# A change to a kernel

A Trainium2 kernel in raw Bass. Each change is traced through the code before it is run; then its result is given, and at the end why.

## The inputs

The reference program's inputs, by name, type and shape:

~~~text
L0_attn_x: float32 [16, 512, 256]
L0_attn_qkv_w: float32 [256, 768]
L0_attn_qkv_b: float32 [768]
L0_attn_rq_w: float32 [256, 64]
L0_attn_rq_b: float32 [64]
L0_attn_rkv_w: float32 [256, 128]
L0_attn_rkv_b: float32 [128]
L0_attn_rout_w: float32 [64, 256]
L0_attn_rout_b: float32 [256]
L0_attn_out_w: float32 [256, 256]
L0_attn_out_b: float32 [256]
L0_attn_gl_w: float32 [16, 1]
L0_attn_gr_w: float32 [16, 1]
L0_ffn_gate_w: float32 [8, 256]
L0_ffn_w_gate: float32 [8, 256, 352]
L0_ffn_w_up: float32 [8, 256, 352]
L0_ffn_w_down: float32 [8, 352, 256]
L0_ffn_sw_gate: float32 [256, 704]
L0_ffn_sw_up: float32 [256, 704]
L0_ffn_sw_down: float32 [704, 256]
~~~

## The kernel

This version passes the check below. Parts that the changes do not touch are left out, as marked.

~~~python
import concourse.bass as bass
from concourse import mybir
from contextlib import ExitStack
from math import prod
class Steps:
    def __init__(self, sem, per, before=0):
        self.sem, self.per, self.before, self.at, self.done = sem, per, before, 0, None
    def begin(self, seq):
        self.seq, self.at = seq, 0
    def next(self):
        self.at += 1
        return self.sem, self.before + self.seq * self.per + self.at
# ... lines 13 to 52 left out
        self.where = {name: (b, k) for b, names in enumerate(uses) for k, name in enumerate(names)}
    def bank(self, name):
        return self.where[name][0]
    def full(self, name):
        return self.fulls[self.bank(name)]
    def free(self, name):
        return self.frees[self.bank(name)]
    def present(self, n, b, upto=None):
        return sum(0 <= n - self.stage[name] < self.seqs for name in self.uses[b][:upto])
    def count(self, seq, name, past):
        b, k = self.where[name]
        n = seq + self.stage[name]
        return sum(self.present(r, b) for r in range(n)) + self.present(n, b, k + past)
    def drained(self, seq, name):
        return self.free(name), self.count(seq, name, 0)
    def read(self, seq, name):
        return self.free(name), self.count(seq, name, 1)
    def filled(self, seq, name):
        return self.full(name), self.count(seq, name, 1)
def sandwich_kernel(nc, x, qkv_w, qkv_b, rq_w, rq_b, rkv_w, rkv_b, rout_w, rout_b, out_w, out_b, gl_w, gr_w,
                    gate_w, w_gate, w_up, w_down, sw_gate, sw_up, sw_down, out):
    f32, f32r, i32 = mybir.dt.float32, mybir.dt.float32r, mybir.dt.int32
    ALU, ACT, AX = mybir.AluOpType, mybir.ActivationFunctionType, mybir.AxisListType
    P = 128
    SEQS, S, D = x.shape
    T = S // P
    C = D // P
    HEADS, HD = 16, D // 16
    G, HG = 4, 4
    PAD = P // HG
    WIN = 2 * P
    LAT, LH = 64, 4
    LC = S // LAT
    DA = D + HEADS
    E, F = w_gate.shape[0], w_gate.shape[2]
    FS = sw_gate.shape[1]
    SCALE = HD ** -0.5
    HALVES, PER_HALF = 2, HEADS // 2
    PAIR = P // 2
# ... lines 92 to 98 stand in the diff
    SETUP_STEPS, NORM_STEPS, TAIL_STEPS, RESIDUAL_STEPS = 20, 2, 5, 4
    ROUTE_STEPS, END_STEPS, WEIGHT_STEPS, LAST_STEPS = 20, 25, 15, 17
    xn2_dram = nc.dram_tensor("xn2_scratch", (SEQS, S, D), f32, kind="Internal").ap()
    with ExitStack() as ctx:
        def sem(name):
            return ctx.enter_context(nc.semaphore(name))
        SB = ctx.enter_context(nc.psum_tensor("bank01", [P, 2, 512], f32))
        KB = ctx.enter_context(nc.psum_tensor("bank23", [P, 2, 512], f32))
        banks = [t[:, k, :] for t in (SB, KB) for k in range(2)]
        psum = banks + [ctx.enter_context(nc.psum_tensor(f"bank{b}", [P, 512], f32)) for b in range(4, 8)]
        ident = ctx.enter_context(nc.sbuf_tensor("ident", [P, P], f32))
        HALF = SEQS // 2
        TILES = SEQS * T
        REGION = SEQS * S + P
        BLOCKS = 2 * TILES + E - 1
        NBLK = BLOCKS + 1
        FCS = -(-FS // P)
        FCE = -(-F // P)
        fs = [min(P, FS - n * P) for n in range(FCS)]
        fe = [min(P, F - n * P) for n in range(FCE)]
        TOP_SCALE, TOP_EPS = 2.5, 1e-20
        CHUNKS = E * C
        R = 4
        assert NBLK % 2 == 0 and CHUNKS == SEQS
        phase = ExitStack()
        def sb(name, shape, dt=f32):
            return phase.enter_context(nc.sbuf_tensor(name, shape, dt))
        def words(*tiles):
            return sum(-(-prod(tile.shape[1:]) // 8) * 8 for tile in tiles)
        def reserve(name, size):
            return sb(name, [P, size])
        ws_h = sb("ws_h", [P, C, 2 * FS], f32r)
        oh_all = sb("oh_all", [P, 2, TILES, E])
        pos_all = sb("pos_all", [P, TILES, 2], i32)
        index_all = sb("index_all", [P, TILES, 2], i32)
        ws_l = sb("ws_l", [P, C, 2 * FS], f32r)
        table = sb("table", [1, 2, NBLK], i32)
        lg_all = sb("lg_all", [P, TILES, E])
        weight = sb("weight", [P, 2, TILES])
# ... lines 138 to 160 left out
        before = sb("before", [P, P])
# ... lines 162 to 216 left out
        with attention:
# ... lines 218 to 222 left out
            prob = sb("prob", [P, SLOTS, HG, WIN])
# ... lines 224 to 256 left out
            row_max = sb("row_max", [P, G, HG, T])
            maxT = sb("maxT", [HG * T, G, P], f32r)
            pvT = sb("pvT", [P, G, S])
# ... lines 260 to 286 left out
            spare = prob[:, 0:2, :, :].rearrange("p u h q -> p (u h q)")
# ... lines 288 to 297 left out
            max_placed = [sem(f"max_placed{g}") for g in range(G)]
# ... lines 299 to 320 left out
            FB = [psum[6], psum[7], psum[5]]
            PV = psum[4]
            def live(i):
                return 0 <= i < SEQS
            def at(i, n):
                return i == n
            units = [(g, b) for g in range(G) for b in range(T)]
            score_full, score_merged, score_free = sem("score_full"), sem("score_merged"), sem("score_free")
            MERGED = G * (T - 1)
            keyed = Banks([[f"T{u}{hp}" for u in range(UNITS)] for hp in range(2)], [sem("keyed_full0"), sem("keyed_full1")],
                          [sem("keyed_free0"), sem("keyed_free1")])
# ... lines 332 to 354 left out
            for par in range(2):
                row = par * PAIR + TERMS
                for buf in range(2):
                    loads.append((kS[row:row + 1, buf, :, :].bitcast(f32), ones.unsqueeze(1).to_broadcast([1, HEADS // 2, S])))
# ... lines 359 to 488 left out
            def rows_copy(act, kind, m):
# ... lines 490 to 493 left out
                elif m > 0:
# ... lines 495 to 589 left out
            def shared_high_part(act, n):
# ... lines 591 to 593 left out
                if n == 2 * C:
                    act.wait_ge(prob_used, UNITS * SEQS)
                nc.scalar.activation(hi, full, ACT.Copy).then_inc(shared_high, 1)
            def shared_low_part(dve, n):
                full, hi, lo = shared_pieces[n]
                if n == 0:
                    dve.wait_ge(prob_used, UNITS * SEQS)
# ... lines 601 to 631 left out
            def _(sp):
                sp.wait_ge(zeroed, 2)
                with nc.allow_non_contiguous_dma(reason="512 biases, once"):
                    for dst, src in loads:
                        sp.dma_start(dst, src).then_inc(weights_in, 16)
# ... lines 637 to 641 left out
                def spread_heads(i, buf, half):
                    if half == 0 and i > 1:
                        for hp in range(2):
                            sp.wait_ge(*keyed.all_filled(i - 1, f"T0{hp}"))
                    tiles = slice(half * HEADS // 4, (half + 1) * HEADS // 4)
                    for j, name, dst, high, low in ((1, "k", kS, (0, 2), 1), (0, "q", qS, (0, 1), 2)):
                        sp.wait_ge((qh_ready, kh_ready)[j], HALVES * i + half + 1)
                        for term in high:
                            for par in range(2):
                                r = par * PAIR + term * HD
                                sp.dma_start(dst[r:r + HD, buf, tiles, :].bitcast(f32),
                                             qk_h[par:P:2, j, :].bitcast(f32)).then_inc(spread[half], 16)
                        sp.wait_ge(*front.read(i, f"{name}{half}"))
                        for par in range(2):
                            r = par * PAIR + low * HD
                            sp.dma_start(dst[r:r + HD, buf, tiles, :].bitcast(f32),
# ... lines 658 to 667 left out
                def body(i, buf):
                    if live(i + 2):
                        load_x(i + 2)
                    if live(i + 1):
                        spread_heads(i + 1, 1 - buf, 0)
                    if live(i - 2):
                        store_x1(i - 2)
                    if live(i + 1):
                        spread_heads(i + 1, 1 - buf, 1)
# ... lines 677 to 684 left out
                for full, src in shared_loads[:2 * C]:
                    sp.dma_start(full, src).then_inc(piece_in[0], 16)
# ... lines 687 to 690 left out
                sp.wait_ge(prob_used, UNITS * SEQS)
                load_rows(sp, "b", 0)
                load_rows(sp, "a", 0)
                for full, src in shared_loads[2 * C:]:
                    sp.dma_start(full, src).then_inc(piece_in[1], 16)
# ... lines 696 to 701 left out
            def _(pool_):
                e = nc.gpsimd
                for tile in (x_res, bqk, brq, brk, latT, rv_mask, wrout, v_sb, rkD, ident):
                    e.memset(tile[:], 0.0)
                e.memset(power[:, :], -0.5)
                e.memset(mask_f, 0.0).then_inc(zeroed, 1)
                pool_.wait_ge(zeroed, 1)
                parts = [latT[LAT:LAT + 1, :]]
                for hp in range(2):
                    parts.append(rv_mask[0:LAT, hp, 32 * hp:32 * hp + HD])
                    parts.append(rv_mask[LAT:P, hp, 32 * hp + HD:32 * hp + 2 * HD])
                for n, part in enumerate(parts):
                    e.memset(part, 1.0).then_inc(zeroed, 1)
                    pool_.wait_ge(zeroed, n + 2)
                e.memset(v_sb[:, :, :, :, HD + 1:HD + 2], 1.0)
                e.memset(rqT[:, :], 1.0)
                e.memset(from_prev[:, :], 1.0)
                e.memset(rk_mask[:, :, :], 1.0).then_inc(consts, 1)
                pool_.wait_ge(consts, 1)
                e.affine_select(out=ident[:, :], in_=ident[:, :], compare_op=ALU.not_equal, fill=1.0, base=0,
                                pattern=[[-1, P]], channel_multiplier=1)
                e.affine_select(out=from_prev[:, :], in_=from_prev[:, :], compare_op=ALU.is_ge, fill=0.0,
                                base=0, pattern=[[1, P]], channel_multiplier=-1)
                e.affine_select(out=mask_f, in_=mask_f, compare_op=ALU.is_ge, fill=NEG,
                                base=0, pattern=[[-P - 1, P]], channel_multiplier=P)
                e.affine_select(out=rkD[:, :, :], in_=rkD[:, :, :], compare_op=ALU.is_gt, fill=NEG,
                                base=-LAT, pattern=[[0, LH], [-1, LAT]], channel_multiplier=1)
                e.affine_select(out=rqT[:, :], in_=rqT[:, :], compare_op=ALU.is_ge, fill=0.0,
                                base=LAT * LC, pattern=[[1, S]], channel_multiplier=-LC)
                e.affine_select(out=rk_mask[:, :, :], in_=rk_mask[:, :, :], compare_op=ALU.is_ge, fill=0.0,
                                base=0, pattern=[[-HD, LH], [0, LAT]], channel_multiplier=1).then_inc(consts, 1)
                pool_.wait_ge(consts, 2)
                e.affine_select(out=rqT[:, :], in_=rqT[:, :], compare_op=ALU.is_ge, fill=0.0,
                                base=LC - 1 - LAT * LC, pattern=[[-1, S]], channel_multiplier=LC)
                e.affine_select(out=rk_mask[:, :, :], in_=rk_mask[:, :, :], compare_op=ALU.is_ge, fill=0.0,
                                base=HD - 1, pattern=[[HD, LH], [0, LAT]], channel_multiplier=-1).then_inc(consts, 1)
                def inverse_root(k, i):
                    pool_.wait_ge(var_ready[k], i + 1)
                    e.tensor_tensor(rstd[:, k, :], var[:, k, :], power[:, :], ALU.pow).then_inc(rstd_ready[k], 1)
                def select(i, u):
                    b = u % T
                    for hp in range(2):
                        pool_.wait_ge(*keyed.read(i, f"T{u}{hp}"))
                    own = prob[:, u % SLOTS, :, 0:P]
                    op = e.affine_select(out=own, in_=own, compare_op=ALU.is_gt, fill=0.0, base=0,
                                         pattern=[[0, HG], [1, P]], channel_multiplier=-1)
                    if b < T - 1:
                        after = prob[:, u % SLOTS, :, P:WIN]
                        op = e.affine_select(out=after, in_=after, compare_op=ALU.is_gt, fill=0.0, base=0,
                                             pattern=[[0, HG], [-P, P]], channel_multiplier=P + 1)
                    op.then_inc(prob_ready, 1)
                def weigh_latents(i, n):
                    if n == 0:
                        pool_.wait_ge(lat_inverse, i + 1)
                    part = lat[:, 2 * n:2 * n + 2, :, :].rearrange("p t h l -> p (t h) l")
                    r = lat_s[:, 2, 2 * n:2 * n + 2, :].rearrange("p t h -> p (t h)")
                    e.tensor_tensor(part, part, r.unsqueeze(2).to_broadcast([P, 2 * LH, LAT]), ALU.mult).then_inc(lat_ready, 1)
                def latent_keys(i):
                    pool_.wait_ge(*front.read(i, "rkv"))
                    if i > 0:
                        pool_.wait_ge(*front.filled(i - 1, "ls1"))
                    e.tensor_tensor(rkD[0:LAT, :, :], rk_mask[0:LAT, :, :], rk_t[0:LAT, :].unsqueeze(1).to_broadcast([LAT, LH, LAT]),
                                    ALU.mult).then_inc(keys_ready, 1)
                def latent_values(i):
                    if i > 0:
                        pool_.wait_ge(*front.filled(i - 1, "lo"))
                    e.tensor_tensor(rvD[:, :, :], rv_mask[:, :, :], rv_t[:, :].unsqueeze(1).to_broadcast([P, 2, LAT]),
                                    ALU.mult).then_inc(values_ready, 1)
                def weigh_remote(i, p):
                    if p == 0:
                        pool_.wait_ge(gate_known, i + 1)
                    ts = slice(2 * p, 2 * p + 2)
                    remote = rem[:, ts, 0:D].rearrange("p t (n d) -> p t n d", d=HD)
                    e.tensor_tensor(remote, remote, gate_s[:, 0, ts, :].unsqueeze(3).to_broadcast([P, 2, HEADS, HD]), ALU.mult
                                    ).then_inc(remote_weighed, 1)
                def mix(i, p):
                    pool_.wait_ge(gated, 2 * i + p + 1)
                    pool_.wait_ge(remote_weighed, 2 * i + p + 1)
                    both = rem[:, 2 * p:2 * p + 2, 0:D]
                    e.tensor_tensor(both.rearrange("p t (n d) -> p t n d", d=HD), loc[:, 2 * p:2 * p + 2, :, 0:HD],
                                    both.rearrange("p t (n d) -> p t n d", d=HD), ALU.add).then_inc(mixed_ready, 1)
                def constants():
                    pool_.wait_ge(prob_used, UNITS * SEQS)
                    e.memset(member[:, :], 0.0)
                    e.memset(all_ones[:, :], 1.0)
                    e.memset(before[:, :], 1.0).then_inc(ffn_zeroed, 1)
                    pool_.wait_ge(ffn_zeroed, 1)
                    e.affine_select(out=before[:, :], in_=before[:, :], compare_op=ALU.is_gt, fill=0.0, base=0,
                                    pattern=[[1, P]], channel_multiplier=-1)
                    e.iota(iota_i[:, 0, :], pattern=[[REGION, E + 1]], base=0, channel_multiplier=1)
# ... lines 792 to 794 left out
                def body(i, buf):
                    prev, nxt = i - 1, i + 1
                    before, after = i - 2, i + 2
                    for u in range(UNITS):
# ... lines 799 to 804 left out
                        if u == 4 and live(after):
                            inverse_root(0, after)
# ... lines 807 to 815 left out
                            mix(prev, u - 11)
                        if u == 12 and live(nxt):
                            latent_values(nxt)
                for i in range(-2, SEQS + 2):
                    body(i, i % 2)
            @block.scalar
            def _(act):
                e = nc.scalar
                def minus_max(i, buf, g):
                    act.wait_ge(*front.filled(i, f"m{g}"))
                    act.wait_ge(max_placed[g], 16 * i)
                    e.activation(maxT[:, g, :], FB[front.bank(f"m{g}")][0:HG * T, 0:P], ACT.Copy,
                                 scale=-1.0).then_inc(front.free(f"m{g}"), 1)
                    act.wait_ge(*front.read(i, f"m{g}"))
                    act.dma_start(qS[TERMS:P:PAIR, buf, 2 * g:2 * g + 2, :].bitcast(f32), maxT[:, g, :].bitcast(f32)).then_inc(max_placed[g], 16)
                def normed(k, i, tile, ts):
                    act.wait_ge(shift_known[k // 2], i + 1)
                    if k == 2:
                        act.wait_ge(stored, 32 * i + 16)
                    for t in ts:
                        op = e.activation(tile[:, t, :], tile[:, t, :], ACT.Identity, scale=rstd[:, k, t:t + 1],
                                          bias=shift[:, k // 2, t:t + 1])
                    if ts[-1] == T - 1:
                        op.then_inc((xn_ready, xn2_ready)[k // 2], 1)
                def turned_x(i):
                    if i > 0:
                        act.wait_ge(*front.filled(i - 1, "q1"))
                    for c in range(C):
                        act.wait_ge(*front.filled(i, f"xT{c}"))
                        e.activation(xT_h[:, c, :], FB[front.bank(f"xT{c}")][:, :], ACT.Identity).then_inc(xTh_ready, 1)
                def pooled(i):
                    act.wait_ge(pool_done, i + 1)
                    if i > 0:
                        act.wait_ge(*front.filled(i - 1, "rkv"))
                    e.activation(pool2[:, :, :, :], pool[:, :, :].unsqueeze(2).to_broadcast([P, C, 2, LAT]), ACT.Copy,
                                 scale=1.0 / LC).then_inc(pool_ready, 1)
                def exps(i, u):
                    w = WIN if u % T < T - 1 else P
                    act.wait_ge(prob_used, max(UNITS * i + u - SLOTS + 1, 0))
                    for hp in range(2):
                        act.wait_ge(*keyed.filled(i, f"T{u}{hp}"))
                        src = KB[:, hp, :].rearrange("p (h q) -> p h q", h=2)
                        e.activation(prob[:, u % SLOTS, 2 * hp:2 * hp + 2, 0:w], src[:, :, 0:w], ACT.Exp,
                                     scale=SCALE).then_inc(keyed.frees[hp], 1)
                def keep_pv(i, g):
                    act.wait_ge(prob_used, UNITS * i + T * (g + 1))
                    if i > 0:
                        act.wait_ge(*front.filled(i - 1, "a3"))
                    e.activation(pvT[:, g, :], PV[:, :], ACT.Copy).then_inc(pv_read, 1)
                def head_high(i, j, half):
                    name = "qk"[j] + str(half)
                    act.wait_ge(*front.filled(i, name))
                    act.wait_ge(spread[1 - half], SPREAD * (i + half))
                    e.activation(qk_h[:, j, :], FB[front.bank(name)][:, :], ACT.Identity,
                                 bias=bqk[:, j, half:half + 1]).then_inc((qh_ready, kh_ready)[j], 1)
                def values(i, buf, t):
                    name = f"v{t}"
                    act.wait_ge(*front.filled(i, name))
                    e.activation(v_sb[:, buf, t, :, 0:VC], FB[front.bank(name)][:, 0:DA].rearrange("p (h w) -> p h w", w=VC),
                                 ACT.Copy).then_inc(front.free(name), 1)
                def keep_local(i, t):
                    act.wait_ge(*front.filled(i, f"a{t}"))
                    act.wait_ge(mixed_ready, 2 * i)
                    e.activation(loc[:, t, :, :], FB[front.bank(f"a{t}")][:, :].rearrange("p (n w) -> p n w", w=PAD)[:, :, 0:HD + 2],
                                 ACT.Copy).then_inc(front.free(f"a{t}"), 1)
                def keep_remote(i, t):
                    act.wait_ge(*front.filled(i, f"r{t}"))
                    act.wait_ge(mixed_ready, 2 * i)
                    if i > 0:
                        act.wait_ge(*front.filled(i - 1, "mix1"))
                    e.activation(rem[:, t, :], FB[front.bank(f"r{t}")][:, 0:DA], ACT.Copy).then_inc(front.free(f"r{t}"), 1)
                def gate_exp(i):
                    act.wait_ge(z_ready, i + 1)
                    e.activation(gate_s[:, 3, :, :], gate_s[:, 2, :, :], ACT.Exp, scale=-1.0).then_inc(sig_exp, 1)
                def mix_high(i, p):
                    name = f"mix{p}"
                    act.wait_ge(*front.filled(i, name))
                    if i > 0:
                        act.wait_ge(*front.filled(i - 1, f"out{p}"))
                    e.activation(mixT_h[:, 2 * p:2 * p + 2, :, :].rearrange("p u c n -> p (u c n)"), FB[front.bank(name)][:, :],
                                 ACT.Copy).then_inc(mixTh_ready, 1)
                def keep_att(i, p):
                    name = f"out{p}"
                    act.wait_ge(*front.filled(i, name))
                    act.wait_ge(x1_ready, i)
# ... lines 901 to 915 left out
                def latent_exp(i):
                    for n in range(2):
                        act.wait_ge(*front.read(i, f"ls{n}"))
                    e.activation(lat[:, :, :, :], lat[:, :, :, :], ACT.Exp, scale=SCALE).then_inc(lat_exp, 1)
                def turned_latents(i):
                    for hp in range(2):
                        act.wait_ge(*front.filled(i, f"lT{hp}"))
                    for hp in range(2):
                        e.activation(latpT[:, hp, :], FB[front.bank(f"lT{hp}")][:, :],
                                     ACT.Copy).then_inc(front.free(f"lT{hp}"), 1)
# ... lines 926 to 931 left out
                def body(i, buf):
                    prev, nxt = i - 1, i + 1
                    before, after = i - 2, i + 2
                    for u in range(UNITS):
                        if u == 0 and live(before):
                            keep_att(before, 1)
                        if u == 3 and live(prev):
                            keep_pv(prev, G - 1)
# ... lines 940 to 948 left out
                        if u == 1:
                            if live(nxt):
                                head_high(nxt, 0, 0)
                            if live(i):
                                minus_max(i, buf, 1)
                                latent_exp(i)
                        if u == 2 and live(nxt):
                            values(nxt, 1 - buf, 0)
                            latent_keys_values(nxt)
                        if u == 3 and live(nxt):
                            values(nxt, 1 - buf, 1)
                            values(nxt, 1 - buf, 2)
                        if u == 4:
# ... lines 962 to 964 left out
                            if live(nxt):
                                values(nxt, 1 - buf, 3)
                        if u == 5:
                            if live(i):
                                minus_max(i, buf, 2)
# ... lines 970 to 994 left out
                        if u == 9:
                            if live(i):
                                minus_max(i, buf, 3)
                        if 6 <= u < 6 + T and live(after):
                            normed(0, after, x_in, (u - 6,))
                        if u == 10 and live(i):
                            turned_latents(i)
                        if u == 11 and live(after):
                            turned_x(after)
# ... lines 1004 to 1010 left out
                        if u == 13:
                            if live(prev):
                                mix_high(prev, 1)
                            if live(nxt):
                                minus_max(nxt, 1 - buf, 0)
                            if live(before):
                                normed(2, before, x_res, (2, 3))
                        if u == 14 and live(after):
                            pooled(after)
# ... lines 1020 to 1034 left out
            def _(dve):
# ... lines 1036 to 1100 left out
                def maxima(i, u):
                    g, b = units[u]
                    own, prev = (SB[:, :, :].rearrange("p a (t w) -> p (a t) w", t=2)[:, :, k * P:(k + 1) * P] for k in (1, 0))
                    if b == 0:
                        dve.wait_ge(score_full, UNITS * i + u + 1)
                    else:
                        dve.wait_ge(score_full, UNITS * i + u + 1)
                        e.copy_predicated(out=own, mask=from_prev[:, :].bitcast(i32).unsqueeze(1).to_broadcast([P, HG, P]), data=prev
                                          ).then_inc(score_merged, 1)
                        dve.wait_ge(score_merged, MERGED * i + g * (T - 1) + b)
                    e.tensor_reduce(row_max[:, g, :, b], own, AX.X, ALU.max).then_inc(score_free, 1)
# ... lines 1112 to 1136 left out
                def xT_low(i, c):
                    src = FB[front.bank(f"xT{c}")]
# ... lines 1139 to 1141 left out
                    op = e.tensor_reduce(pool[:, c, :], src[:, :].rearrange("p (l k) -> p l k", k=LC), AX.X, ALU.add)
                    if c == C - 1:
                        op.then_inc(pool_done, 1)
                    e.tensor_tensor(xT_l[:, c, :], src[:, :], xT_h[:, c, :].bitcast(f32), ALU.subtract
# ... lines 1146 to 1208 left out
                def body(i, buf):
                    prev, nxt = i - 1, i + 1
                    before, after = i - 2, i + 2
                    for u in range(UNITS):
                        if u + AHEAD < UNITS:
                            if live(i):
                                maxima(i, u + AHEAD)
                        elif live(nxt):
                            maxima(nxt, u + AHEAD - UNITS)
# ... lines 1218 to 1224 left out
                        if u == 2:
                            if live(nxt):
                                head_low(nxt, 0, 0)
                            if live(after):
                                norm_stats(after, (0, 1, 2, 3))
# ... lines 1230 to 1233 left out
                        if u == 3:
                            if live(after):
                                norm_scale(after)
# ... lines 1237 to 1240 left out
                        if u == 5:
                            if live(i):
                                latents_inverse()
                            if live(after):
                                shifts(0, after)
# ... lines 1246 to 1269 left out
                        if u in (11, 12) and live(after):
                            xT_low(after, u - 11)
# ... lines 1272 to 1304 left out
            def _(pe):
# ... lines 1306 to 1310 left out
                def window(i, buf, u):
                    g, b = units[u]
                    if b == 0 and g % 2 == 0:
                        pe.wait_ge(spread[g // 2], SPREAD * (i + 1))
                    pe.wait_ge(score_free, UNITS * i + u)
                    if b == 0:
                        for par in range(2):
                            own = SB[:, par, :].rearrange("p (t w) -> p t w", t=2)[:, :, P:WIN]
                            e.matmul(own, ident_r[:, :], mask_first[:, :].unsqueeze(1).to_broadcast([P, 2, P]),
                                     start=True, stop=False, skip_group_check=True)
                    lo, w = (P, P) if b == 0 else (0, WIN)
                    k0 = max(b - 1, 0) * P
                    for hh in range(2):
                        for par in range(2):
                            rows, tile = slice(par * PAIR, par * PAIR + TERMS), 2 * g + hh
                            op = e.matmul(SB[:, par, hh * WIN + lo:(hh + 1) * WIN], qS[rows, buf, tile, b * P:(b + 1) * P],
                                          kS[rows, buf, tile, k0:k0 + w], start=(b > 0), stop=True, skip_group_check=True)
                    op.then_inc(score_full, 1)
                def turn_max(i, g):
                    name = f"m{g}"
                    pe.wait_ge(score_free, UNITS * i + (g + 1) * T)
                    pe.wait_ge(*front.drained(i, name))
                    e.matmul(FB[front.bank(name)][0:HG * T, 0:P], row_max[:, g, :, :].rearrange("p h b -> p (h b)"), ident[:, :],
                             start=True, stop=True, is_transpose=True).then_inc(front.full(name), 1)
                def keyed_scores(i, buf, u):
                    g, b = units[u]
                    w = WIN if b < T - 1 else P
                    if b == 0:
                        pe.wait_ge(max_placed[g], 16 * (i + 1))
                    for par in range(2):
                        pe.wait_ge(*keyed.drained(i, f"T{u}{par}"))
                    for hh in range(2):
                        for par in range(2):
                            rows, tile = slice(par * PAIR, par * PAIR + TERMS + 1), 2 * g + hh
                            op = e.matmul(KB[:, par, hh * WIN:hh * WIN + w], kS[rows, buf, tile, b * P:(b + 1) * P],
                                          qS[rows, buf, tile, b * P:b * P + w], start=True, stop=True)
                            if hh == 1:
                                op.then_inc(keyed.fulls[par], 1)
                def weigh_values(i, buf, u):
                    g, b = units[u]
                    w = WIN if b < T - 1 else P
                    pe.wait_ge(prob_ready, UNITS * i + u + 1)
                    if b == 0:
                        pe.wait_ge(pv_read, G * i + g)
                    for h in range(HG):
                        op = e.matmul(PV[h * PAD:(h + 1) * PAD, b * P:b * P + w], v_sb[:, buf, b, g * HG + h, :],
                                      prob[:, u % SLOTS, 2 * (h % 2) + h // 2, 0:w], start=(b == 0), stop=(b == T - 1),
                                      skip_group_check=True)
                    op.then_inc(prob_used, 1)
                def turn_x(i, c):
                    name = f"xT{c}"
                    pe.wait_ge(xn_ready, i + 1)
                    pe.wait_ge(*front.drained(i, name))
                    for t in range(T):
                        op = e.matmul(FB[front.bank(name)][:, t * P:(t + 1) * P], x_in[:, t, c * P:(c + 1) * P], ident[:, :],
                                      start=True, stop=True, is_transpose=True)
                    op.then_inc(front.full(name), 1)
                def turn_latents(i, hp):
                    name = f"lT{hp}"
                    pe.wait_ge(lat_ready, 2 * i + 2)
                    pe.wait_ge(*front.drained(i, name))
                    for t in range(T):
                        op = e.matmul(FB[front.bank(name)][:, t * P:(t + 1) * P],
                                      lat[:, t, 2 * hp:2 * hp + 2, :].rearrange("p h l -> p (h l)"), ident[:, :],
                                      start=True, stop=True, is_transpose=True)
                    op.then_inc(front.full(name), 1)
                def latent_values(i):
                    pe.wait_ge(values_ready, i + 1)
                    pe.wait_ge(*front.drained(i, "lo"))
                    for hp in range(2):
                        pe.wait_ge(*front.read(i, f"lT{hp}"))
                        part = slice(hp * LAT // 2, (hp + 1) * LAT // 2)
                        op = e.matmul(FB[front.bank("lo")][part, :], rvD[:, hp, part], latpT[:, hp, :], start=True, stop=True)
                    op.then_inc(front.full("lo"), 1)
                def project(i, j, half):
                    name = "qk"[j] + str(half)
                    if (j, half) == (1, 0):
                        for c in range(C):
                            pe.wait_ge(*front.read(i, f"xT{c}"))
                    pe.wait_ge(*front.drained(i, name))
                    w = slice(half * P, (half + 1) * P)
                    for c in range(C):
                        op = exact(FB[front.bank(name)][:, :], wqk_h[:, j, c, w], wqk_l[:, j, c, w],
                                   xT_h[:, c, :], xT_l[:, c, :], c == 0, c == C - 1)
                    op.then_inc(front.full(name), 1)
                def values(i, t):
                    name = f"v{t}"
                    pe.wait_ge(*front.drained(i, name))
                    out_ = FB[front.bank(name)][:, 0:DA]
                    wh, wl = (w[:, :, :, :].rearrange("p c h w -> p c (h w)") for w in (wv_h, wv_l))
# ... lines 1401 to 1420 left out
                def latent_scores(i, n):
                    name = f"ls{n}"
                    pe.wait_ge(*front.read(i, "rq"))
                    pe.wait_ge(keys_ready, i + 1)
                    pe.wait_ge(*front.drained(i, name))
                    for k in range(2):
                        t = 2 * n + k
                        op = e.matmul(FB[front.bank(name)][:, k * WIN:(k + 1) * WIN], rqT[:, t * P:(t + 1) * P],
                                      rkD[:, :, :].rearrange("p h l -> p (h l)"), start=True, stop=True)
                    op.then_inc(front.full(name), 1)
                def turn_local(i, t):
                    name = f"a{t}"
                    if t == 0:
                        pe.wait_ge(pv_read, G * (i + 1))
                    pe.wait_ge(*front.drained(i, name))
                    for g in range(G):
                        op = e.matmul(FB[front.bank(name)][:, g * P:(g + 1) * P], pvT[:, g, t * P:(t + 1) * P], ident[:, :],
                                      start=True, stop=True, is_transpose=True)
                    op.then_inc(front.full(name), 1)
                def remote(i, t):
                    name = f"r{t}"
                    if t == 0:
                        pe.wait_ge(*front.read(i, "lo"))
                    pe.wait_ge(*front.drained(i, name))
                    e.matmul(FB[front.bank(name)][:, 0:DA], latT[:, t * P:(t + 1) * P], wrout[:, :], start=True, stop=True
                             ).then_inc(front.full(name), 1)
                def turn_mix(i, p):
                    name = f"mix{p}"
                    pe.wait_ge(mixed_ready, 2 * i + p + 1)
                    pe.wait_ge(*front.drained(i, name))
                    for k in range(2):
                        for c in range(C):
                            n = k * C + c
                            op = e.matmul(FB[front.bank(name)][:, n * P:(n + 1) * P], rem[:, 2 * p + k, c * P:(c + 1) * P],
                                          ident[:, :], start=True, stop=True, is_transpose=True)
                    op.then_inc(front.full(name), 1)
                def project_out(i, p):
                    name = f"out{p}"
                    pe.wait_ge(*front.read(i, f"mix{p}"))
                    pe.wait_ge(*front.drained(i, name))
                    for k in range(2):
                        dst, t = FB[front.bank(name)][:, k * D:(k + 1) * D], 2 * p + k
                        for c in range(C):
# ... lines 1464 to 1475 stand in the diff
                        if u + AHEAD < UNITS:
                            if live(i):
                                window(i, buf, u + AHEAD)
                        elif live(nxt):
# ... lines 1480 to 1487 stand in the diff
                            if live(i):
                                turn_max(i, 1)
                            if live(nxt):
                                project(nxt, 0, 0)
                        if u == 2 and live(nxt):
                            values(nxt, 0)
                            latent_pool(nxt)
                        if u == 3:
                            if live(nxt):
                                values(nxt, 1)
                                values(nxt, 2)
                            if live(prev):
                                turn_local(prev, 0)
                                remote(prev, 0)
                        if u == 4:
                            if live(prev):
                                turn_local(prev, 1)
                                remote(prev, 1)
                            if live(nxt):
                                values(nxt, 3)
                        if u == 5:
                            if live(i):
                                turn_max(i, 2)
                            if live(prev):
                                turn_local(prev, 2)
                                remote(prev, 2)
                        if u == 6:
                            if live(prev):
                                turn_local(prev, 3)
                                remote(prev, 3)
                            if live(nxt):
                                latent_queries(nxt)
                        if at(i, SEQS) and u == 7:
                            pe.wait_ge(score_free, UNITS * SEQS)
                            turn_rows(pe, "b", 0)
                            pe.wait_ge(router_in, 16 * C)
                            logits(pe, "b", 0)
                            turn_rows(pe, "a", 0)
                        if u == 7 and live(nxt):
                            project(nxt, 1, 1)
                        if u == 8 and live(nxt):
                            project(nxt, 0, 1)
                        if u == 9 and live(i):
                            turn_max(i, 3)
                            turn_latents(i, 0)
                        if u == 10:
                            if live(i):
                                turn_latents(i, 1)
                            if live(after):
                                turn_x(after, 0)
                        if u == 11:
                            if live(after):
                                turn_x(after, 1)
                            if live(i):
                                latent_values(i)
                        if u in (12, 13) and live(prev):
                            turn_mix(prev, u - 12)
                        if u == 13 and live(nxt):
                            turn_max(nxt, 0)
                        if at(i, SEQS) and u == 13:
                            pe.wait_ge(shared_split, 2 * C)
                            for c in range(C):
                                pe.wait_ge(*small.read(0, f"xT{c}a"))
                            gate_up(pe, 0, 0, rT_h, rT_l)
                        if u in (14, 15):
                            if live(prev):
# ... lines 1554 to 1561 stand in the diff
                gate_up(pe, 0, 1, rT_h, rT_l)
                for p in range(2):
                    pe.wait_ge(*front.read(SEQS - 1, f"out{p}"))
        ffn = ExitStack()
        with ffn:
            def sb(name, shape, dt=f32):
                return ffn.enter_context(nc.sbuf_tensor(name, shape, dt))
            blk_loaded = [sem(f"blk_loaded{n}") for n in range(4)]
            blk_stored = [sem("blk_stored0"), sem("blk_stored1")]
            bx_full, bx_high, bx_low = sem("bx_full"), sem("bx_high"), sem("bx_low")
            bg_full, bg_silu, bh_ready = sem("bg_full"), sem("bg_silu"), sem("bh_ready")
            bt_full, bt_high, bt_low = sem("bt_full"), sem("bt_high"), sem("bt_low")
            by_full, by_read = sem("by_full"), sem("by_read")
            down_high, down_low = sem("down_high"), sem("down_low")
            shared = ExitStack()
            with shared:
                zeros = arena[:, 2 * T * D + C * S - D:2 * T * D + C * S]
                work, row = (arena[0:1, k * NBLK * E:(k + 1) * NBLK * E].rearrange("a (b x) -> a b x", x=E) for k in range(2))
                assert 2 * NBLK * E <= 2 * T * D + C * S - D
                @block.sync
                def _(sp):
                    def expert_chunk(k):
                        if k >= CHUNKS:
                            return
                        reached(sp, stage_split, k)
                        x_, c = k // C, k % C
                        for j, w in ((0, w_gate), (1, w_up)):
                            sp.dma_start(chunk_in[:, j * F:(j + 1) * F], w[x_, c * P:(c + 1) * P, :]).then_inc(stage_in, 16)
                    def clear_spare_rows():
                        sp.wait_ge(spare_cleared, 1)
                        sp.wait_ge(spare_ready, 1)
                        for x_ in range(E):
                            row = sp.value_load(spare_rows[0:1, x_:x_ + 1], min_val=0, max_val=E * REGION)
                            sp.dma_start(xg_dram[bass.ds(row, P), :], zeros).then_inc(spare_zeroed, 16)
                        sp.dma_start(xg_dram[E * REGION:E * REGION + P, :], zeros).then_inc(spare_zeroed, 16)
                    expert_chunk(0)
                    load_rows(sp, "b", 2)
                    sp.wait_ge(shared_split, SHARED)
                    for n in range(FCE):
                        sp.dma_start(wd_f[0:fe[n], n, :, :], w_down[:, n * P:n * P + fe[n], :].rearrange("e p d -> p e d")
# ... lines 1602 to 1661 left out
                def _(dve):
# ... lines 1663 to 1667 left out
                    def expert_blocks():
# ... lines 1669 to 1676 left out
                        src, dst = nb, ca
                        for d in (1, 2, 4):
                            link(ending, e.tensor_copy(dst[:, 0:d], src[:, 0:d]))
                            link(ending, e.tensor_tensor(dst[:, d:E], src[:, d:E], src[:, 0:E - d], ALU.add))
                            src, dst = dst, (cb if dst is ca else ca)
                        incl = src
# ... lines 1683 to 1784 left out
            with experts:
# ... lines 1786 to 1824 left out
                def _(act):
                    e = nc.scalar
                    first_part_over(act)
                    e.activation(probs, lg_all[:, :, :], ACT.Exp).then_inc(exp_ready, 1)
# ... lines 1829 to 1948 left out
                def _(pe):
# ... lines 1950 to 1992 left out
                    def step(b, u, m, j=None, chosen=None):
# ... lines 1994 to 2003 left out
                        if always:
                            if m - 2 not in chosen:
                                chosen[m - 2] = expert_of(b - 2)
                            elif m < 5:
# ... lines 2008 to 2286 left out
~~~

## The check

Each version is built for the chip and then run in the instruction-level simulator with its race detector on. The run must end, and the outputs must be finite and agree with the reference within bounds. A version can fail by a data race, a semaphore race, a deadlock, NaN or inf, wrong values, a read of memory that it has not written, or a refusal by the build. The simulator fills memory that was never written with NaN and refuses most reads of bytes that still belong to an earlier tile. The race detector takes semaphore waits and drains, with what follows from them, as order. Queue order serves between TensorE's matmuls and transposes, except in the row-tile case below; on another engine it does not order a compute instruction's write after an earlier compute instruction's read, whatever the distance. It also counts as data races, when nothing orders them, two engines on one PSUM bank and 32-partition quadrant, reads included; two matmuls from different row tiles of one tiling mode into one bank and quadrant; and two Pool instructions in which different Q7 cores both read or both write the same 16 partitions, the cores being counted from each operand's start partition. A wait on an engine's compute instruction covers its earlier compute instructions. Most reads of SBUF or PSUM bytes last written under another tensor's name are refused, padding included.

## Change 1, to the kernel above

~~~diff
--- before.py
+++ after.py
@@ -92,7 +92,7 @@
     TERMS = 3 * HD
     SPREAD = 16 * 2 * 3 * 2
     VC = HD + 1
-    UNITS, SLOTS = G * T, 4
+    UNITS, SLOTS = G * T, 6
     AHEAD, LAG = 7, 3
     EPS, NEG, TINY = 1e-5, -1e30, 1e-30
     RSQRT_SEED = 0x5F3759DF
@@ -1464,12 +1464,13 @@
                             exact(dst, mixT_h[:, t, c, :], mixT_l[:, t, c, :], wout_h[:, c, :], wout_l[:, c, :], c == 0, False)
                         op = e.matmul(dst, ones_r[:, :], bias_o[:, :], start=False, stop=True)
                     op.then_inc(front.full(name), 1)
-                def weigh(i, prev, buf, u):
-                    if u >= LAG:
-                        if live(i):
-                            weigh_values(i, buf, u - LAG)
-                    elif live(prev):
-                        weigh_values(prev, 1 - buf, UNITS + u - LAG)
+                def weigh_pair(i, prev, buf, u):
+                    for v in (u - LAG - 1, u - LAG):
+                        if v >= 0:
+                            if live(i):
+                                weigh_values(i, buf, v)
+                        elif live(prev):
+                            weigh_values(prev, 1 - buf, UNITS + v)
                 def body(i, buf):
                     prev, nxt, after = i - 1, i + 1, i + 2
                     for u in range(UNITS):
@@ -1480,8 +1481,8 @@
                             window(nxt, 1 - buf, u + AHEAD - UNITS)
                         if live(i):
                             keyed_scores(i, buf, u)
-                        if u % T != LAG:
-                            weigh(i, prev, buf, u)
+                        if u % 2 == 0:
+                            weigh_pair(i, prev, buf, u)
                         if u == 0 and live(nxt):
                             project(nxt, 1, 0)
                         if u == 1:
@@ -1554,8 +1555,6 @@
                                 project_out(prev, u - 14)
                             if live(nxt):
                                 latent_scores(nxt, u - 14)
-                        if u % T == LAG:
-                            weigh(i, prev, buf, u)
                 pe.wait_ge(split, 1)
                 for i in range(-2, SEQS + 1):
                     body(i, i % 2)
~~~

### Trace

1. Hunks in order.
 - Hunk 1: `SLOTS` goes from 4 to 6. It alters the shape of `prob` ([P, SLOTS, HG, WIN]), the slot index `u % SLOTS` in `exps`, `select` and `weigh_values`, and the `prob_used` threshold in `exps`.
 - Hunk 2: `weigh` becomes `weigh_pair`, which issues units u-LAG-1 and u-LAG. It touches `prob`, the PV bank, `prob_ready`, `pv_read` and `prob_used`.
 - Hunk 3: the early call runs at even u instead of at u % T != LAG.
 - Hunk 4: the late call at u % T == LAG is removed.

2. Sizes. T comes out as 4: `x_in[:, t, ...]` is turned into a 512-column bank as T blocks of P. So UNITS = G * T = 16. WIN = 256 and HG = 4, so one slot is 4 * 256 * 4 = 4096 bytes per partition. `prob` grows from 16384 to 24576 bytes. The other attention tiles are largely left out, so the SBUF total cannot be formed and a refusal for space cannot be settled from the printed lines.

3. Does every unit still get weighed exactly once, in order? With LAG = 3, u = 0 gives v = -4, -3, which are units 12 and 13 of prev. At u = 2, v = -2, -1 gives 14 and 15 of prev. At u = 4 come 0 and 1 of i, at u = 8 come 4 and 5, and at u = 14 come 10 and 11. The next body continues with 12. The last body, i = SEQS, weighs 12 to 15 of SEQS-1. Sixteen units per sequence, ascending, so the absolute counts of `prob_used` keep their meaning.

4. Does the longer lag block? `exps(i, u)` waits for `max(UNITS * i + u - SLOTS + 1, 0)`, i.e. units through u-6. Before its weigh at even u, the PE has issued units through u-5; at odd u, through u-4. For u = 6 the threshold is 16i+1, and units 0 and 1 were issued at u = 4. For u = 0 it is 16i-5, met by the pair 10, 11 issued at u = 14 of the previous body. The threshold is always reachable from work issued before `keyed_scores(i, u)`.

5. The PV waits. Unit 0 is weighed at u = 4 and waits `pv_read, G * i + g`. That needs `keep_pv(prev, G - 1)`, printed on ScalarE at u == 3, which waits for all 16 units of prev; those are issued at PE u = 2. `turn_local(prev, 0)` at PE u = 3 needs the same copy, again after PE u = 2. Unit 4 moves from the end of u = 7 to u = 8 and needs `keep_pv(i, 0)`, whose input, unit 3, is issued at PE u = 6. The ScalarE place of that call is left out. No cycle is visible in what is printed.

6. PV contents: `start=(b == 0)` for each g, in unchanged order on one engine, and the output slices are unchanged. Pairing puts two b values of one g in a row (0, 1 then 2, 3), never straddling groups. That part is unaffected.

7. Is the threshold in `exps` still the right one for the slot being reused? The slot is `u % SLOTS`, with u restarting at 0 each sequence, while the threshold counts globally and assumes that the previous user is SLOTS units earlier. With 4 slots, 16 % 4 = 0 and both agree across the boundary. With 6, 16 % 6 = 4. In sequence i-1 the last users are: slot 0 unit 12, slot 1 unit 13, slot 2 unit 14, slot 3 unit 15, slot 4 unit 10, slot 5 unit 11. Within a sequence, e.g. u = 8 in slot 2, the previous user is unit 2 and the threshold 16i+3 covers it.

8. First trip across the boundary, i = 1, u = 0. The ACT Exp writes `prob[:, 0, ...]` after `prob_used` >= 16 + 0 - 5 = 11, i.e. units 0 to 10 of sequence 0. The earlier reader of slot 0 is `weigh_values(0, 1 - buf, 12)`, whose increment is the 13th. Thus 11 does not cover it; 13 would be needed.

9. Does some other wait supply the order? `exps` also waits `keyed.filled(i, "T00")` and "T01". On the PE, `keyed_scores(i, buf, u)` stands before `weigh_pair` in the same trip, so those increments come before unit 12's matmuls are even issued. `select` comes after the Exp and cannot help. ScalarE's u = 0 work as printed is `keep_att(before, 1)`, waiting on `out1`, which the PE produced at u = 15 of the preceding body, before this weigh. A wait on the result of `project(nxt, 1, 0)`, issued after the pair, could order ScalarE behind it if it stood ahead of `exps`; ScalarE's lines there are left out. That project runs only under `live(nxt)`, so at i = SEQS-1 it is absent.

10. u = 1: slot 1, previous reader unit 13. `keyed_scores(i, 1)` is issued after units 12 and 13, and MATMULs complete in program order as the Trainium skill's TensorE page states, so `keyed.filled` for T1 covers it. This one is closed by that order.

11. u = 2: slot 2, previous reader unit 14, issued at PE u = 2 after `keyed_scores(i, 2)`. The threshold is 16i-3, units through 12 of prev. `minus_max(i, buf, 1)` at ScalarE u == 1 waits on a PE transpose issued at u = 1, before unit 14. `values(nxt, ...)` at u == 2 again exists only with a live nxt. So at the last boundary slot 2 is open too. At u = 3, slot 3 against unit 15, the keyed wait of trip 3 comes after that pair and covers it.

12. Effect at run time: for slot 0, unit 12 of prev can be read while or after the Exp and the in-place `affine_select` of unit 0 overwrite it. Both writers run on other engines than the reader, so no queue orders them. The Trainium skill's overview says that unsynchronised access by independent engines to the same memory is a hazard. Wrong values may follow, but the unordered pair itself is what the race detector reports.

13. The tail: `prob_used, UNITS * SEQS` still means that all weighing is done, so the waits of `constants`, `shared_high_part` and the loads stay satisfiable. `spare` views slots 0 and 1 of the same tensor, still within its shape.

14. Weighing: the slot index wraps per sequence while the wait counts globally, and 16 is not a multiple of 6. At the last sequence boundary ScalarE's write of slot 0, and likewise slot 2, has no printed order after the PE's read by units 12 and 14. The unseen risk is SBUF space for 8192 more bytes per partition, which would be refused earlier, but nothing printed shows it. Wrong values would come after the race. The forecast is a data race on `prob`.

Verdict before the run: it fails with a data race (chance of passing: 4 in 100).

### Result

The version failed with a data race.

~~~text
RaceCondition: Single-core race (core 0)
WRITE(prob) without proper synchronization with prior op READ(prob) which is PE instruction #398, but this WRITE is only synchronized with PE instructions through #396.
Prior Instruction I-8991 :  PE Matmult wait:S[pv_read]>=3 out=[dt.float32@bank4_set:[[512, 32], [1, 256]]] in=[dt.float32@prob_set:[[6144, 128], [1, 256]], dt.float32@v_sb_set+384:[[4096, 128], [1, 32]]] start_tensor_calc=True stop_tensor_calc=False tile_size=(128, 32) tile_position=(0, 0) 
Current Instruction I-2380 : ACT Activation wait:S[keyed_full0]>=17 out=[dt.float32@prob_set:[[6144, 128], [1, 512]]] in=[dt.float32@bank23_set:[[1024, 128], [1, 512]], 0, 0.25, 0] func=ActivationFunctionType.Exp  update:S[keyed_free0]++1
~~~

## Trying a fix

Step 8 found it: `keyed_full0` >= 17 marks ScalarE's Exp for i = 1, u = 0, and the PE read with `pv_read` >= 3 is unit 12 of sequence 0, both in slot 0 of `prob`. `SLOTS` = 6 exposed it. The three users need globally counted slots.

~~~diff
--- before.py
+++ after.py
@@ -743,9 +743,9 @@
                     for hp in range(2):
                         pool_.wait_ge(*keyed.read(i, f"T{u}{hp}"))
-                    own = prob[:, u % SLOTS, :, 0:P]
+                    own = prob[:, (UNITS * i + u) % SLOTS, :, 0:P]
                     op = e.affine_select(out=own, in_=own, compare_op=ALU.is_gt, fill=0.0, base=0,
                                          pattern=[[0, HG], [1, P]], channel_multiplier=-1)
                     if b < T - 1:
-                        after = prob[:, u % SLOTS, :, P:WIN]
+                        after = prob[:, (UNITS * i + u) % SLOTS, :, P:WIN]
                         op = e.affine_select(out=after, in_=after, compare_op=ALU.is_gt, fill=0.0, base=0,
                                              pattern=[[0, HG], [-P, P]], channel_multiplier=P + 1)
@@ -856,5 +856,5 @@
                         act.wait_ge(*keyed.filled(i, f"T{u}{hp}"))
                         src = KB[:, hp, :].rearrange("p (h q) -> p h q", h=2)
-                        e.activation(prob[:, u % SLOTS, 2 * hp:2 * hp + 2, 0:w], src[:, :, 0:w], ACT.Exp,
+                        e.activation(prob[:, (UNITS * i + u) % SLOTS, 2 * hp:2 * hp + 2, 0:w], src[:, :, 0:w], ACT.Exp,
                                      scale=SCALE).then_inc(keyed.frees[hp], 1)
                 def keep_pv(i, g):
@@ -1355,5 +1355,5 @@
                     for h in range(HG):
                         op = e.matmul(PV[h * PAD:(h + 1) * PAD, b * P:b * P + w], v_sb[:, buf, b, g * HG + h, :],
-                                      prob[:, u % SLOTS, 2 * (h % 2) + h // 2, 0:w], start=(b == 0), stop=(b == T - 1),
+                                      prob[:, (UNITS * i + u) % SLOTS, 2 * (h % 2) + h // 2, 0:w], start=(b == 0), stop=(b == T - 1),
                                       skip_group_check=True)
                     op.then_inc(prob_used, 1)
~~~

For global unit n the previous user of its slot is now n-6, and the existing threshold n-5 counts exactly units 0 to n-6, across every boundary. Writer, mask and reader agree on the slot. No count changes, so no new deadlock. The main risk is that the larger `prob` shifts later tiles, and the left-out overlays of the next phase may then meet other attention tiles, which the first race would have hidden. Chance of passing: 76 in 100.

The patched version passed the check.

The run confirms that the four edited slot expressions close the race and that no second fault shows behind it, in the simulator (the patched version was not run on a chip). The patch cures the fault: it adds no wait and gives up neither the six slots nor the pairing. The forecast's risk of shifted tiles and overlays in left-out lines was a guess and did not come true. The code shows no further place to mend.

## Why change 1 failed

The deciding rule, that a slot's write needs a wait covering its last read, comes from the code and the message. Before the change four slots divided the sixteen units, so an index restarting each sequence and a running count agreed. The try named `SLOTS` = 6 alone, but the pairing has a share: the old `weigh` issued unit 12 at the end of trip 15, ahead of the next sequence's `keyed_scores(i, buf, 0)`, so the Exp's wait on `keyed.filled` would have covered that read even with six slots. `weigh_pair` issues unit 12 in trip 0, after those scores, and leaves only the wrong threshold. The Trainium skill's overview page calls unsynchronised access by independent engines a real hazard, so a chip could feed new probabilities into unit 12's product (not run).

The trace in hindsight. The forecast was right. Steps 7 and 8 decided it, and they hold.

Step 9 left open whether hidden ScalarE lines order the Exp behind `project(nxt, 1, 0)`; the result shows no such order at the first boundary. Step 2's space doubt is settled: the version built, and the message's 6144 elements per partition are the 24576 bytes counted. The place of `keep_pv(i, 0)` in step 5 rested on left-out lines; the patched version, with the same pairing, meets no deadlock.

Step 11's second place, slot 2 against unit 14, is not named by the message. The patched version lacks it: there unit 2 of sequence 1 takes slot 0, last used by unit 12, and its threshold 13 covers that.

To carry over. When a ring's slot count changes, check that a slot index restarting each sequence still agrees with a semaphore threshold counted across sequences: unless the units per sequence are a multiple of the slots, compute the last user of each slot at the boundary.
